# A change to a kernel

A Trainium2 kernel in raw Bass. Each change is traced through the code before it is run; then its result is given, and at the end why.

## The inputs

The reference program's inputs, by name, type and shape:

~~~text
L0_attn_x: float32 [4, 2048, 256]
L0_attn_qkv_w: float32 [768, 256]
L0_attn_qkv_b: float32 [768]
L0_attn_proj_w: float32 [256, 256]
L0_attn_proj_b: float32 [256]
L0_attn_projection_matrix: float32 [64, 16]
L0_ffn_ln_gamma: float32 [256]
L0_ffn_ln_beta: float32 [256]
L0_ffn_mu: float32 [256, 16, 16]
L0_ffn_scale: float32 [1]
L0_ffn_w1: float32 [16, 256, 64]
L0_ffn_b1: float32 [16, 64]
L0_ffn_w2: float32 [16, 64, 256]
L0_ffn_b2: float32 [16, 256]
L1_attn_Wq: float32 [256, 256]
L1_attn_Wk: float32 [256, 256]
L1_attn_Wv: float32 [256, 256]
L1_attn_Wo: float32 [256, 256]
L1_ffn_router_w: float32 [32, 256]
L1_ffn_expert_weights: float32 [32, 256, 256]
~~~

## The kernel

This version passes the check below. Parts that the changes do not touch are left out, as marked.

~~~python
import concourse.bass as bass
from concourse import mybir
from contextlib import ExitStack
import numpy as np
fp32 = mybir.dt.float32
bf16 = mybir.dt.bfloat16
ALU = mybir.AluOpType
ACT = mybir.ActivationFunctionType
AX = mybir.AxisListType.X
ds = bass.ds
B, N, D = 4, 2048, 256
P = 128
TPB = N // P
NT = B * TPB
H, HD = 16, 16
M = 64
DC = D // P
# ... lines 18 to 23 left out
FEAT_EPS = 1e-6
MASKED = -1e30
class Memory:
    def __init__(self, nc, ctx, stage):
        self.nc, self.ctx, self.stage, self.sems = nc, ctx, stage, []
    def sb(self, name, shape, dt=fp32):
        return self.ctx.enter_context(self.nc.sbuf_tensor(f"{self.stage}_{name}", shape, dt))
    def ps(self, name, shape, dt=fp32):
        return self.ctx.enter_context(self.nc.psum_tensor(f"{self.stage}_{name}", shape, dt))
    def sem(self, name):
        self.sems.append(self.ctx.enter_context(self.nc.semaphore(f"{self.stage}_{name}")))
        return self.sems[-1]
# ... lines 36 to 51 left out
def newton_rstd(nc, dve, mean, rstd, st, scratch, ve_ready, root_ready, before, rounds=1):
# ... lines 53 to 66 left out
    for r in range(rounds):
        v.tensor_scalar(ve, var, LN_EPS, None, ALU.add).then_inc(ve_ready, 1)
        dve.wait_ge(root_ready, before + r + 1)
# ... lines 70 to 89 left out
def finish_rstd(nc, mem, keep, st, tiles, rounds):
    scratch = {n: mem.sb(f"ln_{n}", [P, tiles]) for n in ("t1", "t2", "ve", "var")}
    ve_ready, root_ready = mem.sem("ve_ready"), mem.sem("root_ready")
    with nc.Block() as block:
# ... lines 94 to 98 left out
        def _(act):
            for r in range(rounds):
                act.wait_ge(ve_ready, r + 1)
                nc.scalar.activation(scratch["t2"][:, :], scratch["ve"][:, :], ACT.Sqrt).then_inc(root_ready, 1)
def load_and_constants(nc, mem, io, keep, st):
    X = keep["X"]
    ident, identb = keep["ident"], keep["identb"]
    x_loaded = mem.sem("x_loaded")
    made = mem.sem("made")
    xv = io["x"].rearrange("b (t p) d -> b p t d", p=P)
    with nc.Block() as block:
        @block.sync
        def _(sp):
            sp.dma_start(X[:, 0:TPB, :], xv[0]).then_inc(x_loaded, 16)
# ... lines 113 to 121 left out
        def _(dve):
            dve.wait_ge(x_loaded, 16)
            with dve.Fori(0, TPB) as i:
                nc.vector.bn_stats(st[:, ds(i, 1), :], X[:, ds(i, 1), :])
def tables():
    freq = 1.0 / 10000.0 ** (np.arange(0, HD, 2, dtype=np.float32) / HD)
    angle = np.arange(N, dtype=np.float32)[:, None] * freq.astype(np.float32)[None, :]
    return {"cos": np.cos(angle).astype(np.float32), "sin": np.sin(angle).astype(np.float32)}
def linear_attention(nc, mem, io, keep, st):
# ... lines 131 to 137 stand in the diff
    z, zT = mem.sb("z", [P, 4, D]), mem.sb("zT", [P, DC, 512])
    kT = [mem.sb(f"kT{u}", [P, DC, 512]) for u in range(2)]
    qT = mem.sb("qT", [P, TPB // 4, DC, 512])
    vx = [mem.sb(f"vx{u}", [P, 4, H, VW]) for u in range(2)]
    ft = [mem.sb(f"ft{u}", [P, H * M]) for u in range(4)]
    mx = [mem.sb(f"mx{u}", [P, H]) for u in range(2)]
# ... lines 144 to 150 stand in the diff
    fm_sem = mem.sem("fm_loaded")
    fm_zero = mem.sem("fm_zero")
    with nc.Block() as block:
        @block.vector
        def _(dve):
            nc.vector.memset(FM[:, :], 0.0).then_inc(fm_zero, 1)
            nc.vector.memset(zeros[:, :], 0.0)
            nc.vector.memset(NU[:, :, :], 0.0)
            nc.vector.memset(DE[:, :, :], 0.0)
# ... lines 160 to 162 left out
            for u in range(2):
                nc.vector.memset(vx[u][:, :, :, HD:HD + 1], 1.0)
        @block.sync
        def _(sp):
            n = 0
            for dst, src in ((W[:, :, :], io["qkvT"].rearrange("(c p) n -> p c n", p=P)),
                             (PW[:, :, :], io["projT"].rearrange("(c p) n -> p c n", p=P)),
                             (qb[:, :], io["qkv_b"][0:D].rearrange("(c p) -> p c", p=P)),
                             (kb[:, :], io["qkv_b"][D:2 * D].rearrange("(c p) -> p c", p=P)),
                             (vb[:, :], io["qkv_b"][2 * D:3 * D].partition_broadcast(P)),
                             (pb[:, :], io["proj_b"].partition_broadcast(P))):
                with nc.allow_non_contiguous_dma(reason="a bias as columns, once"):
                    sp.dma_start(dst, src).then_inc(w_sem, 16)
# ... lines 176 to 191 stand in the diff
    ring = [u for s in sorted(q_slot) for u in q_slot[s]]
    q_units = [u for u in ring if u[0] != "A"]
    BY_ACT = ("Ea", "Eb", "D")
    QU, KU = len(q_units), 8 * (TPB // 4)
    QA = sum(u[0] in BY_ACT for u in q_units)
    QD = QU - QA
    KA, KD = 6 * (TPB // 4), 2 * (TPB // 4)
    def q_emptied(unit):
        n = q_units.index(unit)
        by_act = unit[0] in BY_ACT
        return by_act, sum((u[0] in BY_ACT) == by_act for u in q_units[:n + 1])
    def k_bank(n):
        return ring.index(("A", n, 0)) % 4 if n < 8 else n % 3
    def bank_user(unit, more):
        n = ring.index(unit) - 4
        while n >= 0 and ring[n][0] == "A" and not more:
            n -= 4
        return ring[n] if n >= 0 else None
    with ExitStack() as sub:
        m = Memory(nc, sub, "la")
        (z_ready, k_unit, k_by_act, k_by_dve, w_done, sub_done, exp_done, kf_ready, ft_used, kv_saved, kv_turned, kv_built,
# ... lines 213 to 228 stand in the diff
            for b in range(1, B):
                sp.dma_start(X[:, b * TPB:(b + 1) * TPB, :], xv[b]).then_inc(x_in, 16)
                sp.wait_ge(x_in, b * 16)
            for g, blocks in enumerate(BLOCKS):
                rows = keep["xg"][g].rearrange("(q n p) d -> q p n d", n=blocks // 4, p=P)
                for n in range(4):
                    sp.dma_start(rows[n], zeros[:, :].unsqueeze(1).broadcast_to([P, blocks // 4, D])).then_inc(zeroed, 16)
                    sp.wait_ge(zeroed, (g * 4 + n) * 16 + 16)
        @block.vector
        def _(dve):
            v = nc.vector
            dve.sem_inc(sub_done, 2)
            dve.sem_inc(q_by_dve, 1)
            def functions(b):
                def normalise(qd, fs):
                    if qd:
                        dve.wait_ge(k_unit, b * KU + 8 * (qd - 1) + 2)
                    for f in fs:
                        t = b * TPB + qd * 4 + f
                        v.tensor_scalar(z[:, f:f + 1, :], X[:, ds(t, 1), :], mean[:, ds(t, 1)], rstd[:, ds(t, 1)],
                                        ALU.subtract, ALU.mult).then_inc(z_ready, 1)
                def values(qd):
                    for w in range(2):
                        n = 8 * qd + 6 + w
                        dve.wait_ge(k_unit, b * KU + n + 1)
                        v.tensor_tensor(vx[qd % 2][:, 2 * w:2 * w + 2, :, 0:HD], R[k_bank(n)][:, :].rearrange("p (a h e) -> p a h e", a=2, h=H),
# ... lines 255 to 261 stand in the diff
                    old = s - 4
                    if 0 <= old < TPB:
                        dve.wait_ge(ft_used, b * TPB + old + 1)
                    elif old >= TPB:
                        dve.wait_ge(q_unit, b * QU + q_units.index(("Eb", old - TPB, 0)) + 1)
                    v.tensor_tensor(ft[s % 4][:, :].rearrange("p (h m) -> p h m", h=H), src,
                                    mx[s % 2][:, :].unsqueeze(2).broadcast_to([P, H, M]), ALU.subtract).then_inc(sub_done, 1)
                def build_kv():
                    dve.wait_ge(kv_turned, b + 1)
                    for g in range(2):
# ... lines 272 to 278 stand in the diff
                    n = q_units.index(unit)
# ... lines 280 to 288 stand in the diff
                        v.tensor_tensor(oT[x % 2][:, h, :], src[:, :], rd[h][:, :], ALU.mult).then_inc(q_by_dve, 1)
                    else:
# ... lines 291 to 299 stand in the diff
                normalise(0, range(4))
                normalise(1, range(4))
                values(0)
            def body(b, more):
                normalise, values, centre, build_kv, empty = functions(b)
                next_normalise, next_values = functions(b + 1)[:2]
                for s in range(LAST_SLOT + 1):
                    if s < 2 * TPB:
                        centre(s)
                    qd, f = s // 4, s % 4
                    if f and qd + 2 < TPB // 4:
                        normalise(qd + 2, ((), (0, 1), (2,), (3,))[f])
                    if f == 3 and qd + 1 < TPB // 4:
                        values(qd + 1)
                    if s == TPB + 2:
                        build_kv()
                    if s == TPB + 8:
                        dve.wait_ge(xb_done, b * TPB + TPB)
# ... lines 318 to 327 stand in the diff
                        sl = ds((b + 1) * TPB, TPB)
                        newton_rstd(nc, dve, mean[:, sl], rstd[:, sl], st[:, sl, :], ln, ve_ready, root_ready, b)
                        next_normalise(0, range(4))
                    if more and s == 2 * TPB + 2:
                        next_normalise(1, range(4))
                if more:
                    next_values(0)
            batches(dve, first, body)
        @block.scalar
        def _(act):
            sc = nc.scalar
            act.sem_inc(q_by_act, 1)
            def functions(b):
                def empty_k(n):
                    qd, kind, c = n // 8, n % 8 // 2, n % 2
                    act.wait_ge(k_unit, b * KU + n + 1)
                    if kind == 0:
                        last = sc.activation(zT[:, c, :], R[k_bank(n)][:, :], ACT.Copy)
                    elif kind == 1:
                        last = sc.activation(kT[qd % 2][:, c, :], R[k_bank(n)][:, :], ACT.Identity, bias=kb[:, c:c + 1])
                    else:
                        last = sc.activation(qT[:, qd, c, :], R[k_bank(n)][:, :], ACT.Identity, bias=qb[:, c:c + 1])
                    last.then_inc(k_by_act, 1)
                def empty_q(unit):
                    kind, x, h = unit
                    n = q_units.index(unit)
                    act.wait_ge(q_unit, b * QU + n + 1)
                    if kind in ("Ea", "Eb"):
                        c = 0 if kind == "Ea" else 4
# ... lines 357 to 378 stand in the diff
                    if s < 2 * TPB:
                        act.wait_ge(sub_done, b * (2 * TPB) + s + 3)
                        sc.activation(ft[s % 4][:, :], ft[s % 4][:, :], ACT.Exp, scale=0.25).then_inc(exp_done, 1)
                    if k_units:
                        empty_k(nxt + 1)
                    if s == TPB + 1:
                        act.wait_ge(ft_used, b * TPB + TPB)
                        sc.activation(kvs[:, :], pKV, ACT.Copy).then_inc(kv_saved, 1)
                    for unit in q_slot.get(s, []):
                        if unit[0] == "D":
                            empty_q(unit)
                        if unit[0] == "A" and more and unit[1] < 6:
                            next_empty_k(unit[1])
                    if more and s == 2 * TPB - 1:
                        act.wait_ge(ve_ready, b + 1)
                        sc.activation(ln["t2"][:, :], ln["ve"][:, :], ACT.Sqrt).then_inc(root_ready, 1)
            batches(act, first, body)
        @block.gpsimd
        def _(pool):
            with pool.Fori(0, B) as b:
                for s in range(TPB):
                    pool.wait_ge(exp_done, b * (2 * TPB) + s + 1)
                    pool.sem_inc(seen, 1)
                    nc.gpsimd.tensor_scalar(ft[s % 4][:, :], ft[s % 4][:, :], 0.125, FEAT_EPS, ALU.mult, ALU.add).then_inc(kf_ready, 1)
                    pool.wait_ge(z_ready, b * TPB + s + 1)
                    pool.sem_inc(seen, 1)
                    nc.gpsimd.tensor_tensor(X[:, ds(b * TPB + s, 1), :], X[:, ds(b * TPB + s, 1), :], pb[:, :].unsqueeze(1), ALU.add).then_inc(xb_done, 1)
        @block.tensor
        def _(pe):
            mm = nc.tensor.matmul
            def functions(b):
# ... lines 410 to 414 left out
                def q_emptied_wait(unit):
                    by_act, count = q_emptied(unit)
                    pe.wait_ge(*((q_by_act, b * QA + count + 1) if by_act else (q_by_dve, b * QD + count + 1)))
                def make_k(n):
                    qd, kind, c = n // 8, n % 8 // 2, n % 2
# ... lines 420 to 426 left out
                    elif kind < 3:
                        col = (0, D, 0)[kind] + c * P
                        pe.wait_ge(k_by_act, b * KA + 6 * qd + 2)
                        for a in range(DC):
                            last = mm(out[:, :], W[:, a, col:col + P], zT[:, a, :], start=(a == 0), stop=(a == DC - 1))
                    else:
                        for w in range(2):
                            f = 2 * c + w
                            for a in range(DC):
                                last = mm(out[:, w * D:(w + 1) * D], zT[:, a, f * P:(f + 1) * P], W[:, a, 2 * D:3 * D],
                                          start=(a == 0), stop=(a == DC - 1))
                    last.then_inc(k_unit, 1)
# ... lines 439 to 448 stand in the diff
                    pe.wait_ge(kf_ready, b * TPB + s + 1)
                    pe.wait_ge(k_by_dve, b * KD + 2 * qd + 2)
                    for blk in range(2):
                        for g in range(2):
                            for j in range(4):
                                h = 8 * blk + 2 * j + g
                                last = mm(pKV[32 * j:32 * j + 32, (2 * blk + g) * M:(2 * blk + g + 1) * M],
                                          vx[qd % 2][:, f, h, :], ft[s % 4][:, h * M:(h + 1) * M],
                                          start=False, stop=True, skip_group_check=True)
                    last.then_inc(ft_used, 1)
                def make_q(unit, more):
                    kind, x, h = unit
# ... lines 461 to 463 left out
                    if user is not None and user[0] == "A":
                        functions(b + 1)[1](user[1])
# ... lines 466 to 469 left out
                    if kind in ("Ea", "Eb"):
                        if kind == "Ea":
                            pe.wait_ge(exp_done, b * (2 * TPB) + TPB + x + 1)
                        for c in range(4):
                            k = c + (4 if kind == "Eb" else 0)
                            last = nc.tensor.transpose(out[:, c * P:(c + 1) * P], ft[x % 4][:, k * P:(k + 1) * P], ident[:, :])
# ... lines 476 to 484 stand in the diff
                        for w in range(2):
                            f = 2 * h + w
                            for c in range(DC):
                                last = mm(out[:, w * D:(w + 1) * D], oT[x % 2][:, c, f * P:(f + 1) * P], PW[:, c, :],
                                          start=(c == 0), stop=(c == DC - 1))
                        last.then_inc(q_unit, 1)
                return make_k, k_emptied, exponents, add_kv, q_emptied_wait, make_q
            def first(b):
                make_k, k_emptied = functions(b)[:2]
# ... lines 494 to 498 left out
            def body(b, more):
                make_k, k_emptied, exponents, add_kv, q_emptied_wait, make_q = functions(b)
                next_make_k, next_k_emptied = functions(b + 1)[:2]
                pe.wait_ge(q_by_act, b * QA + 1)
                pe.wait_ge(q_by_dve, b * QD + 1)
                k_emptied(5)
# ... lines 505 to 511 stand in the diff
                        make_k(nxt)
                        make_k(nxt + 1)
                    if 2 <= s < TPB + 2:
                        add_kv(s - 2)
                    if s == TPB + 2:
                        pe.wait_ge(kv_saved, b + 1)
                        pe.wait_ge(k_by_act, b * KA + KA)
                        pe.wait_ge(k_by_dve, b * KD + KD)
                        for h in range(2):
                            last = nc.tensor.transpose(R[3][:, h * P:(h + 1) * P], kvs[:, h * P:(h + 1) * P], ident[:, :])
                        last.then_inc(kv_turned, 1)
                    for unit in q_slot.get(s, []):
                        if unit[0] != "A":
                            make_q(unit, more)
                        elif more:
                            user = bank_user(unit, True)
                            (next_k_emptied(user[1]) if user[0] == "A" else q_emptied_wait(user))
                            next_make_k(unit[1])
            batches(pe, first, body)
    m.sems.extend(mem.sems)
    m.clear()
def soft_mixture(nc, mem, io, keep, st):
    X, mean, rstd, ident = keep["X"], keep["mean"], keep["rstd"], keep["ident"]
# ... lines 535 to 560 left out
    loads, mu_loaded = mem.sem("loads"), mem.sem("mu_loaded")
    made, ss_ready, root_ready, sumd = (mem.sem(n) for n in ("made", "ss_ready", "root_ready", "sumd"))
    with ExitStack() as sub:
# ... lines 564 to 567 left out
        def _(sp):
            n = 0
            for dst, src in ((mu[:, :, :], io["mu"].rearrange("(c p) n -> p c n", p=P)),
# ... lines 571 to 580 left out
                with nc.allow_non_contiguous_dma(reason="a bias as columns, once"):
                    sp.dma_start(dst, src).then_inc(loads if n else mu_loaded, 16)
# ... lines 583 to 594 left out
        def _(dve):
# ... lines 596 to 603 left out
            dve.wait_ge(root_ready, 1)
# ... lines 605 to 616 left out
        def _(act):
            act.wait_ge(ss_ready, 2)
            nc.scalar.activation(sq[:, 0, :], ty[:, :], ACT.Sqrt).then_inc(root_ready, 1)
# ... lines 620 to 625 left out
    xn_ready, sqd, nroot, ssr = (mem.sem(n) for n in ("xn_ready", "sqd", "nroot", "ssr"))
    with ExitStack() as sub:
        block = sub.enter_context(nc.Block())
        @block.vector
        def _(dve):
            v = nc.vector
            with dve.Fori(0, NT // 4) as q:
# ... lines 633 to 636 left out
                for j in range(4):
                    v.scalar_tensor_tensor(XN[:, ds(q * 4 + j, 1), 0:D], XN[:, ds(q * 4 + j, 1), 0:D], rstd[:, ds(q * 4 + j, 1)],
                                           bet[:, :].unsqueeze(1), ALU.mult, ALU.add).then_inc(xn_ready, 1)
# ... lines 640 to 654 left out
        def _(act):
            with act.Fori(0, NT // 4) as q:
                act.drain()
                for j in range(4):
                    act.wait_ge(xn_ready, q * 4 + j + 1)
                    nc.scalar.activation(C[j][:, :], XN[:, ds(q * 4 + j, 1), 0:D], ACT.Square,
                                         accum_out=ss[:, ds(q * 4 + j, 1)]).then_inc(sqd, 1)
            act.wait_ge(ssr, 1)
            nc.scalar.activation(rs[:, :], ss[:, :], ACT.Sqrt).then_inc(nroot, 1)
    with ExitStack() as sub:
        m = Memory(nc, sub, "sm2")
        xs_ready, seen = m.sem("xs_ready"), m.sem("seen")
        XS = [m.sb(f"XS{f}", [P, D]) for f in range(4)]
        trB, xnT_ready, lgB, L_ready = (m.sem(n) for n in ("trB", "xnT_ready", "lgB", "L_ready"))
        cm_ready, cmT, dg_ready, mr_ready = (m.sem(n) for n in ("cm_ready", "cmT", "dg_ready", "mr_ready"))
        sub_done, ed_ready, ed_used = (m.sem(n) for n in ("sub_done", "ed_ready", "ed_used"))
        si_ready, siT_done, siT_ready, h_done, hp_ready, so_done, so_ready = (m.sem(n) for n in (
            "si_ready", "siT_done", "siT_ready", "h_done", "hp_ready", "so_done", "so_ready"))
        C_ready, trD, CT_ready, mmD, x_ready = (m.sem(n) for n in ("C_ready", "trD", "CT_ready", "mmD", "x_ready"))
# ... lines 674 to 680 left out
        def _(dve):
# ... lines 682 to 684 left out
            with dve.Fori(0, B) as b:
# ... lines 686 to 707 left out
                for q in range(QT):
                    dve.wait_ge(ed_used, b * QT + q + 1)
                    v.tensor_tensor(Ed[q % 2][:, :, :], L[:, q * 4:q * 4 + 4, :],
                                    mrow[:, :].unsqueeze(1).broadcast_to([P, 4, NS]), ALU.subtract).then_inc(sub_done, 1)
# ... lines 712 to 722 left out
                def add(i, k):
                    for u in range(2):
# ... lines 725 to 728 left out
                        v.scalar_tensor_tensor(X[:, ds(t, 1), :], pL[u][:, 0, :].unsqueeze(1), rr[:, ds(t, 1)],
                                               X[:, ds(t, 1), :], ALU.mult, ALU.add).then_inc(x_ready, 1)
# ... lines 731 to 734 left out
        def _(act):
# ... lines 736 to 738 left out
            with act.Fori(0, B) as b:
                def turn_in(i, k):
                    for u in range(2):
# ... lines 742 to 744 left out
                        s.activation(xnT[2 * k + u][:, :, :], pT[u][:, :, :], ACT.Copy).then_inc(xnT_ready, 1)
                in_pairs(act, turn_in, lambda i, k: None)
                for q in range(QT):
                    act.wait_ge(sub_done, b * QT + q + 1)
                    s.activation(Ed[q % 2][:, :, :], Ed[q % 2][:, :, :], ACT.Exp).then_inc(ed_ready, 1)
                act.wait_ge(siT_done, b + 1)
                s.activation(siT[:, :, :], pL[0][:, :, :], ACT.Copy).then_inc(siT_ready, 1)
# ... lines 752 to 758 left out
                def mix(i, k):
                    for u in range(2):
                        t = b * TPB + i * 2 + u
                        act.wait_ge(trD, t + 1)
                        s.activation(C[2 * k + u][:, :].unsqueeze(1), L[:, ds(i * 2 + u, 1), :], ACT.Exp,
                                     bias=nrm[:, ds(i * 2 + u, 1)], accum_out=rs[:, ds(t, 1)]).then_inc(C_ready, 1)
                def turn_out(i, k):
                    for u in range(2):
# ... lines 767 to 769 left out
                        s.activation(xnT[2 * k + u][:, :, :], pT[u][:, :, :], ACT.Copy).then_inc(CT_ready, 1)
                in_pairs(act, mix, turn_out)
        @block.gpsimd
        def _(pool):
            with pool.Fori(0, NT // 4) as q:
                for f in range(4):
                    pool.wait_ge(trB, q * 4 + f + 1)
                    pool.sem_inc(seen, 1)
                    nc.gpsimd.tensor_copy(XS[f][:, :].unsqueeze(1), XN[:, ds(q * 4 + f, 1), 0:D]).then_inc(xs_ready, 1)
        @block.tensor
        def _(pe):
            mm = nc.tensor.matmul
            for sem_, n in ((trB, 4), (lgB, 4), (ed_used, 2), (trD, 4), (mmD, 4)):
                pe.sem_inc(sem_, n)
            with pe.Fori(0, B) as b:
                pe.wait_ge(x_ready, b * TPB + 2)
                def turn(i, k):
# ... lines 787 to 855 left out
def project_qkv(nc, mem, io, keep, nn):
    X, mean, rstd, ident = keep["X"], keep["mean"], keep["rstd"], keep["ident"]
# ... lines 858 to 867 left out
    z_ready, turned, zT_ready, qk_done, v_done, rot_ready, v_ready, rec_ready, sq_ready, own_ready, summed = (mem.sem(n) for n in (
        "z_ready", "turned", "zT_ready", "qk_done", "v_done", "rot_ready", "v_ready", "rec_ready", "sq_ready", "own_ready", "summed"))
    rqk_turned, qkT_ready = mem.sem("rqk_turned"), mem.sem("qkT_ready")
    seen, ones_made = mem.sem("seen"), mem.sem("ones_made")
    w_loaded, angles_loaded = mem.sem("w_loaded"), mem.sem("angles_loaded")
    qkT_stored = [mem.sem(f"qkT_stored{k}") for k in range(2)]
    v_stored = [mem.sem(f"v_stored{f}") for f in range(4)]
# ... lines 875 to 882 left out
    first_in, first_step, first_split, first_out, ones_free = (mem.sem(n) for n in ("first_in", "first_step", "first_split", "first_out", "ones_free"))
    qkT_d = keep["qkT"].rearrange("(b g) r n -> b r g n", g=G)
    v_d = keep["v"].rearrange("(b g) t p e -> b g t p e", g=G)
    with nc.Block() as block:
        @block.sync
        def _(sp):
# ... lines 889 to 891 left out
            for b in range(B):
                for dst, src in ((cos, io["cos"]), (sin, io["sin"])):
                    sp.dma_start(dst[:, b * TPB:(b + 1) * TPB, :], src.rearrange("(t p) j -> p t j", p=P)).then_inc(angles_loaded, 16)
# ... lines 895 to 931 left out
        def _(dve):
# ... lines 933 to 937 left out
            dve.wait_ge(angles_loaded, 16 * 2 * B)
# ... lines 939 to 942 left out
            def rotate(t, f):
                u = f % 2
                src = pQK[u][:, :].rearrange("p (h i a) -> p h i a", h=2 * H, a=2)
# ... lines 946 to 972 left out
        def _(pool):
# ... lines 974 to 990 left out
            def split(qd):
                g = nc.gpsimd
                cols = slice(qd * 512, qd * 512 + 512)
                src, parts = first[:, cols], first_parts[:, :, cols]
                n = qd * 3
                g.tensor_copy(parts[:, 0, :], src).then_inc(first_step, 1)
                pool.wait_ge(first_step, n + 1)
                g.tensor_tensor(src, src, parts[:, 0, :], ALU.subtract).then_inc(first_step, 1)
                pool.wait_ge(first_step, n + 2)
                g.tensor_copy(parts[:, 1, :], src).then_inc(first_step, 1)
                pool.wait_ge(first_step, n + 3)
                g.tensor_tensor(parts[:, 2, :], src, parts[:, 1, :], ALU.subtract).then_inc(first_split, 1)
# ... lines 1003 to 1011 left out
        def _(act):
# ... lines 1013 to 1015 left out
            def turn(q, f):
                act.wait_ge(turned, q * 4 + f + 5)
                nc.scalar.activation(zT[f][:, :, :], pT[f % 2][:, :, :], ACT.Copy).then_inc(zT_ready, 1)
            def value(q, f):
                act.wait_ge(v_done, q * 4 + f + 1)
                act.wait_ge(v_stored[f], q * 16 + 16)
                nc.scalar.activation(rv[f][:, :, :].rearrange("p x (a e) -> p x a e", a=3)[:, :, 0::2, :],
                                     pV[f % 2][:, :].rearrange("p (x a e) -> p x a e", a=2, e=HD), ACT.Copy).then_inc(v_ready, 1)
# ... lines 1024 to 1027 left out
            def empty(q, j, k, f):
# ... lines 1029 to 1031 left out
                nc.scalar.activation(qkT[k][:, :, f * P:(f + 1) * P], pR[f % 2][:, :, :], ACT.Copy).then_inc(qkT_ready, 1)
# ... lines 1033 to 1053 left out
        def _(pe):
            mm = nc.tensor.matmul
# ... lines 1056 to 1058 left out
            def turn(q, f):
# ... lines 1060 to 1095 left out
def bound_scores(nc, mem, io, keep, nn):
# ... lines 1097 to 1102 left out
    km_ready, km_turned, dg_ready, spread, squared, rooted, gap_ready, gap_turned = (mem.sem(n) for n in (
# ... lines 1104 to 1166 left out
def load_terms(sp, keep, n, QT, KT, cols, done):
    src = keep["terms"]
    for x, (dst, terms) in enumerate(((QT, TERMS_Q), (KT, TERMS_K))):
        for slot, part in enumerate(terms):
            rows = src[ds(n, 1), part, x * 64:(x + 1) * 64, cols].rearrange("i (h e) n -> (i e) h n", h=4)
            sp.dma_start(dst[slot * HD:(slot + 1) * HD, :, cols], rows).then_inc(done, 16)
def row_maxima(nc, mem, io, keep):
# ... lines 1174 to 1179 left out
    made, qk_in, split, parts_out, terms_in, scored, reduced, mx_done = (mem.sem(n) for n in (
# ... lines 1181 to 1185 left out
    with nc.Block() as block:
# ... lines 1187 to 1193 left out
        def _(sp):
            need = sp.value_load(need_max[0:1, 0:1], min_val=0, max_val=1)
            with sp.If(need > 0):
                sp.sem_inc(parts_out, 16)
                with sp.Fori(0, B * G) as n:
                    sp.wait_ge(mx_done, n + 1)
                    for qd in range(4):
                        sp.wait_ge(split, n * 4 + qd + 1)
                        sp.dma_start(qk[:, :].unsqueeze(1), keep["qkT"][ds(n, 1), :, qd * 512:(qd + 1) * 512].rearrange("i r n -> r i n")).then_inc(qk_in, 16)
# ... lines 1203 to 1208 left out
        def _(dve):
            need = dve.value_load(need_max[0:1, 0:1], min_val=0, max_val=1)
            with dve.If(need > 0):
# ... lines 1212 to 1215 left out
                with dve.Fori(0, B * G) as n:
# ... lines 1217 to 1227 left out
                    v.tensor_scalar(nmax[:, ds(n, 1), :, :].rearrange("p i h t -> p i t h"), pm[:, :, :, 0].unsqueeze(1), -1.0, None, ALU.mult).then_inc(mx_done, 1)
# ... lines 1229 to 1247 left out
def attention(nc, mem, io, keep):
# ... lines 1249 to 1256 left out
    UNITS, PLACE = [], {}
    for n, (c, kb) in enumerate(STEPS):
        width = 512 - max(0, kb - 4 * c) * P
        per = min(4, 1024 // width) if width <= 256 else 2
# ... lines 1261 to 1264 left out
    NU = len(UNITS)
# ... lines 1266 to 1268 left out
    for turn in TURNS:
# ... lines 1270 to 1283 left out
    scored, exp_done, masked, pv_done, out_copied, divided, split, sh_turned, sh_split, sh_out, seen = (mem.sem(n) for n in (
        "scored", "exp_done", "masked", "pv_done", "out_copied", "divided", "split", "sh_turned", "sh_split", "sh_out", "seen"))
    ones_made = mem.sem("ones_made")
    qk_in, parts_out, v_loaded, stored = ([mem.sem(f"{x}{k}") for k in range(2)] for x in ("qk_in", "parts_out", "v_loaded", "stored"))
    terms_in = [[mem.sem(f"terms_in{k}{x}") for x in range(2)] for k in range(2)]
# ... lines 1289 to 1298 left out
    with nc.Block() as block:
        @block.gpsimd
        def _(pool):
            def body(it, par, j, more):
                for u in MASKS:
                    n, heads, banks, width = UNITS[u]
                    pool.wait_ge(exp_done, it * NU + u + 4)
                    if len(heads) == 2:
                        d, of = PT[u % 6][:, 0:2, 0:P], [[0, 2], [1, P]]
                    elif banks == 2:
                        d, of = PT[u % 6][:, 0:2, :].rearrange("p b (x w) -> p (b x) w", w=256)[:, :, 0:P], [[0, 4], [1, P]]
                    else:
                        d, of = PT[u % 6][:, 0, :].rearrange("p (x w) -> p x w", w=P), [[0, 4], [1, P]]
                    nc.gpsimd.affine_select(out=d, in_=d, compare_op=ALU.is_ge, fill=0.0, base=0, pattern=of,
                                            channel_multiplier=-1).then_inc(masked, 1)
            iterations(lambda: None, body)
        @block.sync
        def _(sp):
# ... lines 1317 to 1336 left out
            def load_v(n, par):
                sp.dma_start(V[par][:, :, :], keep["v"][ds(n, 1), :, :, :].rearrange("i t p e -> p (i t) e")).then_inc(v_loaded[par], 16)
            def keep_out(it, c):
                sp.wait_ge(divided, it * QC + c + 2)
                for h in range(4):
                    sp.dma_start(keep["ao"][ds(it, 1), h, :, c * 512:(c + 1) * 512].rearrange("i e n -> e i n"),
                                 aT[c % 2][32 * h + h % 2 * HD:32 * h + h % 2 * HD + HD, :].unsqueeze(1)).then_inc(stored[c % 2], 16)
# ... lines 1344 to 1353 left out
            def body(it, par, j, more):
                n = it + 1
                if more:
                    load_qk(n, 0)
                    load_qk(n, 1)
                    sp.wait_ge(pv_done, it * NST + AHEAD)
                    load_v(n, 1 - par)
                keep_out(it, 0)
                if more:
                    keep_parts(n, 0)
                    load_qk(n, 2)
                    keep_parts(n, 1)
                    load_qk(n, 3)
                    sp.wait_ge(scored, it * NU + 1)
                    load_half(n, 1 - par, 0)
                keep_out(it, 1)
                if more:
                    keep_parts(n, 2)
                    keep_parts(n, 3)
                    load_half(n, 1 - par, 1)
                keep_out(it, 2)
                keep_out(it, 3)
# ... lines 1376 to 1379 left out
        def _(dve):
# ... lines 1381 to 1402 left out
            def first():
                for x, a in enumerate((slice(0, P), slice(P, 8 * P))):
                    src = shT[:, a] if x else pS[1][:, 0, 0:P]
# ... lines 1406 to 1413 left out
            def body(it, par, j, more):
                n = it + 1
                finish(it, 0)
                if it == 0:
                    v.memset(KT[1][KR:KS, :, :], 1.0).then_inc(ones_made, 1)
                if more:
                    split_quarter(n, 0)
                    split_quarter(n, 1)
                finish(it, 1)
                if more:
                    split_quarter(n, 2)
                    split_quarter(n, 3)
                finish(it, 2)
                finish(it, 3)
            iterations(first, body)
        @block.scalar
        def _(act):
            act.sem_inc(exp_done, 3)
            def body(it, par, j, more):
                for u, (n, heads, banks, width) in enumerate(UNITS):
                    act.wait_ge(scored, it * NU + u + 2)
                    user = UNITS[u - 6][0] if u >= 6 else UNITS[u - 6][0] - NST
                    act.wait_ge(pv_done, it * NST + user + 1 + AHEAD)
                    nc.scalar.activation(PT[u % 6][:, 0:banks, 0:width], pS[u % 3][:, 0:banks, 0:width], ACT.Exp,
                                         scale=HD ** -0.5).then_inc(exp_done, 1)
            iterations(lambda: None, body)
        @block.tensor
        def _(pe):
            mm = nc.tensor.matmul
# ... lines 1443 to 1491 left out
            def body(it, par, j, more):
                for i, turn in enumerate(TURNS):
                    if i + LAG < NTURN:
                        for n in TURNS[i + LAG]:
                            scores(it, par, j, n)
                    elif more:
                        for n in TURNS[i + LAG - NTURN]:
                            scores(it + 1, 1 - par, j + par, n)
                    for n in turn:
                        values(it, par, j, n)
# ... lines 1502 to 1504 left out
def tail(nc, mem, io, keep, st):
    X, mean, rstd, ident = keep["X"], keep["mean"], keep["rstd"], keep["ident"]
    wt, dest, which = keep["wt"], keep["dest"], keep["which"]
    i32 = mybir.dt.int32
    NB, NX, NY, NS_, NO = 4, 4, 2, 4, 8
# ... lines 1510 to 1518 left out
    Wo, R, Rc = mem.sb("Wo", [P, DC, D]), mem.sb("R", [P, DC, E1]), mem.sb("Rc", [P, DC, E1])
# ... lines 1520 to 1529 left out
    M = [[mem.sb(f"M{k}{u}", [P, TPB, E1], bf16) for u in range(2)] for k in range(2)]
# ... lines 1531 to 1543 left out
    small_loaded, w_loaded, projected, x_ready, turned, xT_ready, l_done, l_taken, made, summed, rc_ready = (mem.sem(n) for n in (
        "small_loaded", "w_loaded", "projected", "x_ready", "turned", "xT_ready", "l_done", "l_taken", "made", "summed", "rc_ready"))
    ve_ready, root_ready, mean_ready, masks_ready, less_max, exps = (mem.sem(n) for n in (
# ... lines 1547 to 1553 left out
    x_in = [mem.sem(f"x_in{k}") for k in range(NX)]
    y_out = [mem.sem(f"y_out{k}") for k in range(NY)]
    got = [mem.sem(f"got{s}") for s in range(NS_)]
    bank = [mem.ps(f"bank{n}", [P, 512]) for n in range(8)]
# ... lines 1558 to 1569 left out
        t0, tiles = TAIL[g]
        for s in range(NO):
            eng.wait_ge(sent[s], 32 * len(range(s, t0 + tiles, NO)))
    with nc.Block() as block:
# ... lines 1574 to 1640 left out
        def _(dve):
            v = nc.vector
            wide = lambda a: a.unsqueeze(2).broadcast_to([P, TPB, E1])
# ... lines 1644 to 1820 left out
        def _(act):
            s = nc.scalar
            def turn(n):
# ... lines 1824 to 1882 left out
        def _(pe):
            mm = nc.tensor.matmul
# ... lines 1885 to 1895 left out
            def turn(n, src):
# ... lines 1897 to 1980 left out
def build(nc, io):
    with ExitStack() as ctx:
        mem = Memory(nc, ctx, "all")
        keep = {"X": mem.sb("X", [P, NT, D]), "ident": mem.sb("ident", [P, P]), "identb": mem.sb("identb", [P, P], bf16),
                "mean": mem.sb("mean", [P, NT]), "rstd": mem.sb("rstd", [P, NT])}
        st = mem.sb("stats", [P, NT, 6])
# ... lines 1987 to 1993 left out
        keep["xg"] = [nc.dram_tensor(f"rows_in{g}", (blocks * P, D), fp32).ap() for g, blocks in enumerate(BLOCKS)]
# ... lines 1995 to 1999 left out
        keep["terms"] = nc.dram_tensor("score_terms", (B * G, 3, P, N), bf16).ap()
# ... lines 2001 to 2044 left out
    io, arrays = {}, {}
    for name, a in laid.items():
        arrays[f"in_{name}"] = a
        io[name] = nc.dram_tensor(f"in_{name}", a.shape, _mybir.dt.from_np(a.dtype), kind="ExternalInput").ap()
# ... lines 2049 to 2053 left out
~~~

## The check

Each version is built for the chip and then run in the instruction-level simulator with its race detector on. The run must end, and the outputs must be finite and agree with the reference within bounds. A version can fail by a data race, a semaphore race, a deadlock, NaN or inf, wrong values, a read of memory that it has not written, or a refusal by the build. The simulator fills memory that was never written with NaN and refuses most reads of bytes that still belong to an earlier tile.

## Change 1, to the kernel above

~~~diff
--- before.py
+++ after.py
@@ -131,7 +131,7 @@
     X, mean, rstd, ident = keep["X"], keep["mean"], keep["rstd"], keep["ident"]
     W = mem.sb("qkv_w", [P, DC, 3 * D])
     PW = mem.sb("proj_w", [P, DC, D])
-    FM = mem.sb("feature_w", [P, 8 * M])
+    FM = mem.sb("feature_w", [P, 2 * M])
     qb, kb = mem.sb("qb", [P, DC]), mem.sb("kb", [P, DC])
     vb, pb = mem.sb("vb", [P, D]), mem.sb("pb", [P, D])
     zeros = mem.sb("zeros", [P, D])
@@ -144,7 +144,9 @@
     kvs = mem.sb("kvs", [P, G * M])
     NU, DE = mem.sb("NU", [P, 8, 2 * HD]), mem.sb("DE", [P, 8, 2 * HD])
     FT = [mem.sb(f"FT{u}", [P, 8, 512]) for u in range(2)]
-    dn, rd = ([mem.sb(f"{n}{h}", [P, 512]) for h in range(2)] for n in ("dn", "rd"))
+    dn, dT = mem.sb("dn", [P, 512]), mem.sb("dT", [P, TPB, 32])
+    rc = mem.sb("rc", [P, TPB, 4])
+    wide, rd = ([mem.sb(f"{n}{h}", [P, 512]) for h in range(2)] for n in ("wide", "rd"))
     oT = [mem.sb(f"oT{u}", [P, DC, 512]) for u in range(2)]
     ln = {n: mem.sb(f"ln_{n}", [P, TPB]) for n in ("t1", "t2", "ve", "var")}
     w_sem = mem.sem("weights")
@@ -176,16 +178,16 @@
                 n += 16
             sp.wait_ge(fm_zero, 1)
             for hl in range(8):
-                sp.dma_start(FM[hl * HD:(hl + 1) * HD, hl * M:(hl + 1) * M], io["pmT"]).then_inc(fm_sem, 16)
+                sp.dma_start(FM[hl * HD:(hl + 1) * HD, hl % 2 * M:(hl % 2 + 1) * M], io["pmT"]).then_inc(fm_sem, 16)
             sp.wait_ge(fm_sem, 8 * 16)
             sp.wait_ge(w_sem, n)
     q_slot = {}
     for e in range(TPB):
         q_slot.setdefault(TPB + e + 2, []).extend([("Ea", e, 0), ("Eb", e, 0)])
     for qd in range(TPB // 4):
-        for h in range(2):
-            q_slot.setdefault(TPB + 4 * qd + 6 + h, []).extend([("D", qd, h), ("N", qd, h)])
-        q_slot.setdefault(TPB + 4 * qd + 8, []).extend([("P", qd, 0), ("P", qd, 1)])
+        q_slot.setdefault(TPB + 4 * qd + 6, []).append(("D", qd, 0))
+        q_slot.setdefault(TPB + 4 * qd + 7, []).extend([("N", qd, 0), ("N", qd, 1)])
+        q_slot.setdefault(TPB + 4 * qd + 9, []).extend([("P", qd, 0), ("P", qd, 1)])
     LAST_SLOT = max(q_slot)
     for n in range(8):
         q_slot[2 * TPB + (0, 0, 1, 1, 2, 2, 3, 3)[n]].append(("A", n, 0))
@@ -213,16 +215,15 @@
          q_unit, q_by_act, q_by_dve, xb_done, seen) = (m.sem(n) for n in (
              "z_ready", "k_unit", "k_by_act", "k_by_dve", "w_done", "sub_done", "exp_done", "kf_ready", "ft_used", "kv_saved",
              "kv_turned", "kv_built", "q_unit", "q_by_act", "q_by_dve", "xb_done", "seen"))
-        x_in, ve_ready, root_ready, zeroed = (m.sem(n) for n in ("x_in", "ve_ready", "root_ready", "zeroed"))
+        x_in, ve_ready, root_ready, zeroed, rc_ready, widened = (m.sem(n) for n in ("x_in", "ve_ready", "root_ready", "zeroed", "rc_ready", "widened"))
         pW = [m.ps(f"pW{i}", [P, H * M]) for i in range(2)]
         R = [m.ps(f"R{i}", [P, 512]) for i in range(4)]
         pKV = R[3][:, 0:G * M]
         block = sub.enter_context(nc.Block())
         def batches(eng, first, body):
             first(0)
-            with eng.Fori(0, B - 1) as b:
-                body(b, True)
-            body(B - 1, False)
+            for b in range(B):
+                body(b, b < B - 1)
         @block.sync
         def _(sp):
             xv = io["x"].rearrange("b (t p) d -> b p t d", p=P)
@@ -255,7 +256,7 @@
                                         vb[:, :].rearrange("p (h e) -> p h e", h=H).unsqueeze(1).broadcast_to([P, 2, H, HD]),
                                         ALU.add).then_inc(k_by_dve, 1)
                 def centre(s):
-                    dve.wait_ge(w_done, b * (2 * TPB) + s + 1)
+                    dve.wait_ge(w_done, b * TPB + s // 2 + 1)
                     src = pW[s % 2][:, :].rearrange("p (h m) -> p h m", h=H)
                     v.tensor_reduce(mx[s % 2][:, :], src, AX, ALU.max)
                     dve.drain()
@@ -272,7 +273,8 @@
                         rows = slice(g * M, (g + 1) * M)
                         src = R[3][rows, 0:2 * P].rearrange("p (c e) -> p c e", e=VW)
                         v.tensor_copy(NU[rows, :, g * HD:(g + 1) * HD], src[:, :, 0:HD])
-                        last = v.tensor_copy(DE[rows, :, g * HD:(g + 1) * HD], src[:, :, HD:HD + 1].broadcast_to([M, 8, HD]))
+                        for h in range(2):
+                            last = v.tensor_copy(DE[rows, 4 * h:4 * h + 4, 2 * h + g:2 * h + g + 1], src[:, 4 * h:4 * h + 4, HD:HD + 1])
                     last.then_inc(kv_built, 1)
                 def empty(unit):
                     kind, x, h = unit
@@ -280,9 +282,14 @@
                     if kind == "D":
                         by_act, count = q_emptied(unit)
                         dve.wait_ge(q_by_act, b * QA + count + 1)
-                        v.reciprocal(rd[h][:, :], dn[h][:, :])
+                        v.transpose(dT[:, :, :].rearrange("p t r -> p (t r)"), dn[:, :])
                         dve.drain()
+                        v.reciprocal(rc[:, :, :], dT[:, :, 0:4]).then_inc(rc_ready, 1)
                         return
+                    if kind == "N":
+                        dve.wait_ge(widened, b * (TPB // 4) + x + 1)
+                        v.transpose(rd[h][:, :], wide[h][:, :])
+                        dve.drain()
                     dve.wait_ge(q_unit, b * QU + n + 1)
                     src = R[ring.index(unit) % 4]
                     if kind == "N":
@@ -291,9 +298,10 @@
                         t = b * TPB + 4 * x + 2 * h
                         v.tensor_tensor(X[:, ds(t, 2), :], X[:, ds(t, 2), :], src[:, :].rearrange("p (a d) -> p a d", a=2), ALU.add)\
                          .then_inc(q_by_dve, 1)
-                        dve.drain()
-                        for a in range(2):
-                            v.bn_stats(st[:, ds(t + a, 1), :], X[:, ds(t + a, 1), :])
+                        if b == B - 1:
+                            dve.drain()
+                            for a in range(2):
+                                v.bn_stats(st[:, ds(t + a, 1), :], X[:, ds(t + a, 1), :])
                 return normalise, values, centre, build_kv, empty
             def first(b):
                 normalise, values = functions(b)[:2]
@@ -318,10 +326,13 @@
                     for unit in q_slot.get(s, []):
                         if unit[0] not in ("Ea", "Eb", "A"):
                             empty(unit)
-                    if more and TPB <= s < 2 * TPB:
-                        if s == TPB:
+                    if more and s < TPB:
+                        if s == 0:
                             dve.wait_ge(x_in, b * 16 + 16)
-                        t = (b + 1) * TPB + s - TPB
+                        t = (b + 1) * TPB + s
+                        v.bn_stats(st[:, ds(t, 1), :], X[:, ds(t, 1), :])
+                    if b and s < TPB:
+                        t = (b - 1) * TPB + s
                         v.bn_stats(st[:, ds(t, 1), :], X[:, ds(t, 1), :])
                     if more and s == 2 * TPB - 1:
                         dve.drain()
@@ -357,22 +368,31 @@
                         sc.activation(FT[x // 4 % 2][:, c:c + 4, x % 4 * P:(x % 4 + 1) * P], R[ring.index(unit) % 4][:, :].rearrange("p (c t) -> p c t", c=4),
                                       ACT.Copy, scale=0.125, bias=FEAT_EPS).then_inc(q_by_act, 1)
                     else:
-                        if x:
-                            act.wait_ge(q_by_dve, b * QD + q_emptied(("N", x - 1, h))[1] + 1)
-                        sc.activation(dn[h][:, :], R[ring.index(unit) % 4][:, :], ACT.Copy, bias=FEAT_EPS).then_inc(q_by_act, 1)
-                return empty_k, empty_q
+                        act.wait_ge(rc_ready, b * (TPB // 4) + x)
+                        sc.activation(dn[:, :], R[ring.index(unit) % 4][:, :], ACT.Copy, bias=FEAT_EPS).then_inc(q_by_act, 1)
+                def widen(qd):
+                    act.wait_ge(rc_ready, b * (TPB // 4) + qd + 1)
+                    if qd:
+                        act.wait_ge(q_by_dve, b * QD + q_emptied(("N", qd - 1, 1))[1] + 1)
+                    for h in range(2):
+                        last = sc.activation(wide[h][:, :].rearrange("p (t g e) -> p t g e", t=TPB, g=2),
+                                             rc[:, :, 2 * h:2 * h + 2].unsqueeze(3).broadcast_to([P, TPB, 2, HD]), ACT.Copy)
+                    last.then_inc(widened, 1)
+                return empty_k, empty_q, widen
             def first(b):
                 empty_k = functions(b)[0]
                 for n in range(6):
                     empty_k(n)
             def body(b, more):
-                empty_k, empty_q = functions(b)
+                empty_k, empty_q, widen = functions(b)
                 next_empty_k = functions(b + 1)[0]
                 for s in range(LAST_SLOT + 1):
                     nxt = (s // 4 + 1) * 8 + s % 4 * 2
                     k_units = s % 4 < 3 and nxt < KU
                     if k_units:
                         empty_k(nxt)
+                    if ("N", (s - TPB - 7) // 4, 0) in q_slot.get(s, []):
+                        widen((s - TPB - 7) // 4)
                     for unit in q_slot.get(s, []):
                         if unit[0] in ("Ea", "Eb"):
                             empty_q(unit)
@@ -439,10 +459,14 @@
                 def exponents(s):
                     qd, f = s % TPB // 4, s % 4
                     pe.wait_ge(k_by_act, b * KA + 6 * qd + (4 if s < TPB else 6))
-                    pe.wait_ge(sub_done, b * (2 * TPB) + s + 1)
+                    pe.wait_ge(sub_done, b * (2 * TPB) + s + 2)
                     src = kT[qd % 2] if s < TPB else qT[:, qd]
-                    for c in range(DC):
-                        last = mm(pW[s % 2][:, c * 512:(c + 1) * 512], src[:, c, f * P:(f + 1) * P], FM[:, :], start=True, stop=True)
+                    for turn in range(4):
+                        for w in range(2):
+                            for c in range(DC):
+                                r = (2 * w + c + turn) % 4
+                                last = mm(pW[w][:, c * 512 + r * P:c * 512 + (r + 1) * P], src[32 * r:32 * r + 32, c, (f + w) * P:(f + w + 1) * P],
+                                          FM[32 * r:32 * r + 32, :], start=True, stop=True)
                     last.then_inc(w_done, 1)
                 def add_kv(s):
                     qd, f = s // 4, s % 4
@@ -476,9 +500,10 @@
                         last.then_inc(q_unit, 1)
                     elif kind in ("D", "N"):
                         q_emptied_wait(("Eb", 4 * x + 3, 0))
-                        for j in range(4):
-                            c = 4 * h + j
-                            last = mm(out[32 * j:32 * j + 32, :], (NU if kind == "N" else DE)[:, c, :], FT[x % 2][:, c, :], start=True, stop=True)
+                        for c in range(8) if kind == "D" else range(4 * h, 4 * h + 4):
+                            j = c % 4
+                            last = mm(out[32 * j:32 * j + 32, :], (NU if kind == "N" else DE)[:, c, :], FT[x % 2][:, c, :],
+                                      start=kind == "N" or c < 4, stop=kind == "N" or c >= 4)
                         last.then_inc(q_unit, 1)
                     else:
                         pe.wait_ge(q_by_dve, b * QD + q_emptied(("N", x, 1))[1] + 1)
@@ -505,7 +530,7 @@
                 k_emptied(7)
                 mm(pKV, zeros[:, 0:P], zeros[:, :], start=True, stop=True)
                 for s in range(LAST_SLOT + 1):
-                    if s < 2 * TPB:
+                    if s < 2 * TPB and s % 2 == 0:
                         exponents(s)
                     nxt = (s // 4 + 1) * 8 + s % 4 * 2
                     if nxt < KU:
~~~

### Trace

1. The hunks in order.
 - `FM` narrows to `[P, 2 * M]`.
 - `dn` becomes single. `dT`, `rc` and `wide` are new, and `rd` stays a pair.
 - The eight FM loads go to columns `hl % 2 * M`.
 - D is one unit per quad in slot 22+4qd, both N units follow in 23+4qd, and P moves to 25+4qd.
 - Semaphores `rc_ready` and `widened` are added, and `batches` unrolls in Python.
 - `centre` waits on `b * TPB + s // 2 + 1`.
 - `DE` is built one column per head.
 - DVE `empty` transposes, takes reciprocals and signals. N transposes `wide` back.
 - `bn_stats` of the finished rows moves to the next batch, and those of the next batch to slots 0 to 15.
 - ACT gains `widen`, and its D copy waits on `rc_ready`.
 - `exponents` does two tiles in 32-row pieces, on even slots only.
 - The D matmul accumulates eight blocks into one bank.

2. FM contents. Head `hl` lands on rows 16hl, columns 0 or 64. Row group r (32r to 32r+31) therefore holds heads 2r and 2r+1 block-diagonally, and `memset` supplies the zeros. `src[32r:32r+32, c, ...]` holds the same two heads, and the output is columns `c*512 + r*128` of 128. Over turns 0 to 3, r takes all four values for each (w, c), so all 1024 columns of both `pW` tiles are written. The layout equals the old one.

3. Can different row tiles meet in one bank? Turn 0 writes r0→pW0 bank 0, r1→pW0 bank 1, r2→pW1 bank 0, r3→pW1 bank 1. Turn 1 begins with r1→pW0 bank 0. Row group 1 is still busy with the second matmul of turn 0, which was issued after r0's. The Trainium skill's TensorE page states that matmuls start and complete in program order, so r0's write to that bank is finished when row group 1 frees. The last piece of turn 1, r0→pW1 bank 1, likewise follows r3→pW1 bank 0, which needs the row group of turn 0's r3→pW1 bank 1. No overlap follows. Each `start=True` writes its own columns and nothing accumulates there, so cleared bits lose no data.

4. Counts for pairs. `sub_done` starts at 2. Pair s overwrites tiles last used by s-2 and s-1, so centre(s-1) is required: 2+s. The line says `+ s + 2`. `w_done` rises 16 times per batch; s=0 and 1 wait for 1, s=31 for 16, and batch 1 starts at 16. f is 0 or 2, so `f + w` stays at most 3 inside one quad, already awaited through `k_by_act`.

5. Could the earlier exponents deadlock? PE slot 24 waits for centre(23), which comes after DVE slot 22 with D. That needs the ACT copy of D in slot 22, for which PE issued D in slot 22. centre(23) needs Eb 3, issued in slot 21. In the K half centre(s-1) needs `ft_used` for s-5, given in slot s-3. Everything points backwards.

6. Denominators. `DE[rows g, 4h:4h+4, 2h+g]` gives D row 32j+2h+g for head 2(4h+j)+g. c=0..3 start in quadrants 0..3, and c=4..7 add there. The skill's PSUM page makes zero regions per bank and quadrant, so the four starts do not clear one another. The other columns of DE stay zero from the memset, so `dn` is finite everywhere.

7. Block transposes. `dT[32j+a, 32t+r] = dn[32j+r, 32t+a]`, so `dT[:, :, 0:4]` holds the four denominators of token 32t+a. `wide[h]` has 16*2*16 = 512 columns, filled from `rc[:, t, 2h+g]`. Transposed back, row 32j+16g+e, column 32t+a is the reciprocal for head 2(4h+j)+g, matching NU's columns `g * HD`. Both are 32×32 blocks SBUF to SBUF, which the DVE page supports; the ACT operand with a zero step has three free dimensions.

8. Reuse of the small buffers.
 - `dn`: ACT waits for `rc_ready` of b*4+x, incremented after the transpose, a drain and the reciprocal of the preceding quad.
 - `rc`: the next reciprocal follows DVE's `widened` wait in the preceding N.
 - `wide`: for qd>0 `widen` waits for N(qd-1,1). For qd=0 of a later batch it waits for `rc_ready` b*4+1, which DVE issues after the last N's transpose and drain.
 - `rd`: written and read by DVE with a drain between.

 In slot 23 ACT calls `widen` after D of slot 22, so `(s - TPB - 7) // 4` gives 0; slot 35 gives 3. No slot other than 23, 27, 31 and 35 contains its N.

9. Does the ring still work? Its length is 32+4+8+8+8 = 60, with A0..A7 at 43, 44, 49, 50, 52, 53, 56, 57: banks 3, 0, 1, 2, 0, 1, 0, 1. Formerly these were banks 0 and 1 alternately. Slots 32 to 35 all exist as keys for the append. P(2,0) at 47 follows A0, emptied by ACT in slot 32. N(3,0) at 54 follows A3, emptied in slot 33. A4 follows P(2,1), emptied by DVE in slot 33. A6 and A7 are emptied by `next_values` after slot 37, and no earlier PE unit waits for them.

10. First batch on those banks. The waits in `first` of PE are left out. If a unit waits two units back, A4 (bank 0, last A1), A5 (bank 1, last A2), A6 and A7 are all covered; nothing printed shows a failure. R[3] now receives A0, but the body calls `k_emptied(5)` and `k_emptied(7)` before the zeroing `mm(pKV, ...)`.

11. Statistics. Batch b loads statistics for b+1 after `x_in` reaches 16(b+1), the count the sync loop reaches. Rows of b-1 were written by DVE itself at slots up to 37 of b-1, while the deferred read of tile 12 falls in slot 12; many drains lie between. Batch 3 takes its own at once, after `dve.drain()`. Every `st` tile is covered, and the normalisation of b-1 was read earlier. `if b` is legal because b is now a Python integer.

12. Units and space. `q_emptied` counts from the list, so QA=36 and QD=16 follow it. FT quad x is reread by N in slot 23+4x, before ACT overwrites it from slot 26+4x on, ordered by PE's queue. Space grows by 4.25 KiB minus 1.5 KiB; a total cannot be formed from the printed lines.

13. Weighing. No fault was found. The riskiest accesses are the row-tile writes to shared banks, closed by the rotation `r = (2 * w + c + turn) % 4`, and the four interleaved accumulations in D, closed by their separate quadrants. What remains open is the left-out bank waits of `first` and the build's view of those groups. The forecast is that the version passes.

Verdict before the run: it passes the check (chance of passing: 81 in 100).

### Result

The version failed with a data race.

~~~text
PsumBankConflict: PSUM bank conflict (core 0): PE WRITE(la_pW0) and the earlier PE WRITE(la_pW0) both use PSUM bank 0, partitions 0-31, and nothing orders them: the earlier instruction is PE instruction #26 and engine PE is only synchronized with PE instructions through #24. PSUM collision: two Tensor Engine matmuls from different row tiles (stationary operands at SBUF partitions 0 and 32, tiling mode 32x128) write the same PSUM bank quadrant (partitions 0-127 and 0-127) without ordering. The PE array runs different row tiles of one tiling mode concurrently; on trn2 this is NRT error 1004 (PSUM_COLLISION) at 4 or more fp32 columns per matmul and silently wrong sums at 1-2 columns.
Prior Instruction I-2697 :  PE Matmult wait:S[la_sub_done]>=2 out=[dt.float32@la_pW0_set:[[1024, 128], [1, 128]]] in=[dt.float32@la_feature_w_set:[[128, 32], [1, 128]], dt.float32@la_kT0_set:[[1024, 32], [1, 128]]] start_tensor_calc=True stop_tensor_calc=True tile_size=(32, 128) tile_position=(0, 0) 
Current Instruction I-2701 :  PE Matmult out=[dt.float32@la_pW0_set+128:[[1024, 128], [1, 128]]] in=[dt.float32@la_feature_w_set+4096:[[128, 32], [1, 128]], dt.float32@la_kT0_set+32768:[[1024, 32], [1, 128]]] start_tensor_calc=True stop_tensor_calc=True tile_size=(32, 128) tile_position=(32, 0) 
~~~

## Trying a fix

The message names two PE writes to bank 0 of `la_pW0`. I-2697 uses row tile 0 and no output offset: turn 0, w=0, c=0, r=0. I-2701 uses row tile 32 and offset +128: turn 1, w=0, c=0, r=1. PE is synchronized only through #24, before the earlier write, #26. The change's `for turn` loop gives each bank four row tiles with no wait. Step 3 took program order as enough, but row tiles run concurrently.

A turn's four pieces use four banks, so only turns need ordering. Counting each turn's last matmul in `w_done` and waiting on it before the next orders every bank. It keeps the pieces and the layout `centre` reads. `centre` must then count four per pair.

~~~diff
--- before.py
+++ after.py
@@ -257,5 +257,5 @@
                                         ALU.add).then_inc(k_by_dve, 1)
                 def centre(s):
-                    dve.wait_ge(w_done, b * TPB + s // 2 + 1)
+                    dve.wait_ge(w_done, 4 * (b * TPB + s // 2 + 1))
                     src = pW[s % 2][:, :].rearrange("p (h m) -> p h m", h=H)
                     v.tensor_reduce(mx[s % 2][:, :], src, AX, ALU.max)
@@ -463,4 +463,5 @@
                     src = kT[qd % 2] if s < TPB else qT[:, qd]
                     for turn in range(4):
+                        pe.wait_ge(w_done, 4 * (b * TPB + s // 2) + turn)
                         for w in range(2):
                             for c in range(DC):
@@ -468,5 +469,5 @@
                                 last = mm(pW[w][:, c * 512 + r * P:c * 512 + (r + 1) * P], src[32 * r:32 * r + 32, c, (f + w) * P:(f + w + 1) * P],
                                           FM[32 * r:32 * r + 32, :], start=True, stop=True)
-                    last.then_inc(w_done, 1)
+                        last.then_inc(w_done, 1)
                 def add_kv(s):
                     qd, f = s // 4, s % 4
~~~

Each turn now starts after the last matmul of the turn before, and matmuls complete in order, so no bank meets two row tiles unordered. Pairs stay ordered through `sub_done`. `w_done` rises 4 per pair, 64 per batch, 256 in all; each PE wait asks only for increments already issued, so none deadlocks, and no space is added. The remaining risk is a fault hidden behind the first: D's interleaved accumulation, the block transposes or left-out bank waits. Chance of passing: 80 in 100.

The patched version passed the check.

The run confirms that waiting between turns closes the conflict and that the changed counts hold; the patched version was not run on a chip. It cures the fault, as PE now really waits. It gives up overlap between turns, and orders slightly more than needed: all of a turn waits for the preceding turn's last piece, and the wait at turn 0 is already implied by `sub_done`. The printed code shows no second place.

## Why change 1 failed

The deciding rule is on the PSUM page of the Trainium skill: different row tiles may not access one bank at the same time, and software must synchronise them. Before the change, full 128-row matmuls left no second row tile to meet, and `sub_done` ordered reuse of a bank.

Unsynchronised writes from different row tiles of one tiling mode into one bank quadrant are forbidden on the chip too: the skill page measured error 1004 at four or more columns. Whether this spacing collides there was not run.

The trace in hindsight. Step 3 went wrong: "r0's write to that bank is finished when row group 1 frees". The TensorE page, which it cites for program order, also says that matmuls of distinct row groups run concurrently and that the drain of one matmul overlaps the fill of the next, so a freed row group does not show that an earlier write has landed. Listing the writers of `pW[0]` bank 0 as r = 0, 1, 2, 3 with no wait between them would have shown the hazard. Step 13 repeated the error by closing the risk with the rotation line.

Step 9 holds on a recount. The call of `next_values` stands after `for s in range(LAST_SLOT + 1)`, and the last P is in slot 25+12 = 37. The old ring has 64 units with A0..A7 at 48, 49, 52, 53, 56, 57, 60 and 61, so those were banks 0 and 1 alternately.

To carry over. When a change splits a matmul into pieces at different SBUF start partitions, list every row group that writes each PSUM bank quadrant and look for a wait or an explicit drain between different ones of one tiling mode; program order on the PE queue does not count as one.
